# A change to a kernel

A Trainium2 kernel in raw Bass. Each change is traced through the code before it is run; then its result is given, and at the end why.

## The inputs

From the reference program:

~~~python
kernel_name = 'mk_adaln_attn_ffn_d1_seqx_r8_93ae92'
~~~

The reference program's inputs, by name, type and shape:

~~~text
x: float32 [128, 32, 128]
itok_B_0_2: int32 [128]
itok_B_0_63: int32 [128]
L0_cond_W1: float32 [128, 32]
L0_cond_b1: float32 [32]
L0_cond_v: float32 [32]
L0_attn_W_kv_down: float32 [128, 128]
L0_attn_W_k_up: float32 [128, 128]
L0_attn_W_v_up: float32 [128, 128]
L0_attn_W_q: float32 [128, 128]
L0_attn_W_q_rope: float32 [128, 32]
L0_attn_W_k_rope: float32 [128, 32]
L0_attn_W_o: float32 [128, 128]
L0_cond2_W: float32 [64, 128, 128]
L0_cond2_b: float32 [64, 128]
L0_ffn_gate_w: float32 [64, 128]
L0_ffn_gate_bias: float32 [64]
L0_ffn_We_gate: float32 [64, 128, 64]
L0_ffn_We_up: float32 [64, 128, 64]
L0_ffn_We_down: float32 [64, 64, 128]
L0_ffn_Ws_gate: float32 [128, 64]
L0_ffn_Ws_up: float32 [128, 64]
L0_ffn_Ws_down: float32 [64, 128]
~~~

## The kernel

This version passes the check below. Parts that the changes do not touch are left out, as marked.

~~~python
import numpy as np
import concourse.bass as bass
from concourse import mybir
from concourse.alu_op_type import AluOpType as ALU
from contextlib import ExitStack
F32 = mybir.dt.float32
F32R = mybir.dt.float32r
I32 = mybir.dt.int32
ACT = mybir.ActivationFunctionType
AX = mybir.AxisListType.X
P = 128
D = 128
SEQ = 32
NSEQ = 128
HEADS, HD = 16, 8
ROPE = 32
TOK = 512
NBLK = NSEQ * SEQ // TOK
TILES = TOK // P
SPT = P // SEQ
SPB = TOK // SEQ
CATS = 64
E, F = 64, 64
GROUPS, PER_GROUP, TOP_GROUPS, TOP_K = 8, 8, 4, 8
ROUTE_SCALE = 2.5
NPAIR = E // 2
UNITS = NPAIR + 1
# ... lines 28 to 41 left out
def shape_constants():
# ... lines 43 to 55 left out
    for i, n in enumerate((counts[0] - counts[2], counts[1] - counts[2], counts[2])):
# ... lines 57 to 66 left out
def adaln_attention_moe(nc, x_tok, x_feat, prompt, cats, cond_w, cond_b, weights, consts, gate_bias,
                        we_gate, we_up, we_down, ws_gu, ws_down, out):
    ctx = ExitStack()
    with ctx:
# ... lines 71 to 78 left out
        with ExitStack() as early:
            def sb_early(name, shape):
                return early.enter_context(nc.sbuf_tensor(name, shape, F32))
            wg_raw, wu_raw = sb_early("wg_raw", [P, UNITS, P]), sb_early("wu_raw", [P, NPAIR, P])
            wd_raw = sb_early("wd_raw", [P, UNITS, D])
            stats = sb_early("stats", [P, 8, NSEQ // SPT])
            pick = sb_early("pick", [P, 2, 2, P])
            x_early = sb_early("x_early", [P, 6, TOK])
        wg_lo, wu_lo = sb("wg_lo", [P, UNITS, P], F32R), sb("wu_lo", [P, NPAIR, P], F32R)
        wd_lo = sb("wd_lo", [P, UNITS, D], F32R)
        NH = 4
        c_hi1, c_lo1 = sb("c_hi1", [P, TOK], F32R), sb("c_lo1", [P, TOK], F32R)
        hid_hi, hid_lo = sb("hid_hi", [P, NH, TOK], F32R), sb("hid_lo", [P, NH, TOK], F32R)
        wg_hi, wu_hi = sb("wg_hi", [P, UNITS, P], F32R), sb("wu_hi", [P, NPAIR, P], F32R)
        wd_hi = sb("wd_hi", [P, UNITS, D], F32R)
        c_hi0, c_lo0 = sb("c_hi0", [P, TOK], F32R), sb("c_lo0", [P, TOK], F32R)
# ... lines 95 to 98 left out
        cat_row = sb("cat_row", [CATS, NSEQ], I32)
        cat_bias = sb("cat_bias", [P, NSEQ])
        xf = sb("xf", [P, TOK])
        s_t = sb("s_t", [P, NG, TILES * HG * SEQ])
        small = sb("small", [P, 16])
        h_feat = sb("h_feat", [P, TOK])
        q_sb = sb("q_sb", [P, TOK])
        k_blk = sb("k_blk", [P, HG, TOK])
# ... lines 107 to 110 left out
        rope_sum = sb("rope_sum", [2 * ROPE, TOK])
        k_rope = sb("k_rope", [ROPE, TOK])
# ... lines 113 to 117 left out
        x2_next = sb("x2_next", [P, TOK])
        c2_tok = att[:, :, :, :].rearrange("p t h d -> p (t h d)")
        c2 = sb("c2", [P, TOK])
# ... lines 121 to 125 left out
        cw_feat = sb("cw_feat", [2 * E, TOK // 2])
        c_hi, c_lo = [c_hi0, c_hi1], [c_lo0, c_lo1]
        NCW = 4
        cwb = sb("cwb", [P, NCW, TOK])
        hid = sb("hid", [P, NH, TOK])
        y = sb("y", [P, TOK])
        xf_in = [x_early[:, i, :] for i in range(4)] + [cwb[:, i, :] for i in range(4)]
        xt_in = [x_early[:, 4, :], x_early[:, 5, :]] + [xf[:, :]] * (NBLK - 2)
        q_first = x_early[:, 0:NG, :]
        wcat_first = wd_raw[:, NPAIR - SPB:NPAIR, :]
# ... lines 136 to 138 left out
        sel = hid[:, 0:2, :].rearrange(tiles32, l=SEQ)
        pool_act = [s_t[:, 0, :], s_t[:, 1, :], rt[:, :, :].rearrange("p a n -> p (a n)")]
        pt_i = best[:, :, :].rearrange("p a n -> p (a n)")[:, 0:NSEQ // SPT].bitcast(I32)
        cat_table = c2[0:CATS, 0:D]
        onehot = c2[0:CATS, D:D + NSEQ]
        cw_dram = nc.dram_tensor("cw_scratch", [E, NSEQ * SEQ], F32).ap()
        banks = ctx.enter_context(nc.psum_tensor("banks", [P, 8, 512], F32))
# ... lines 146 to 155 stand in the diff
                q_ps rope_ps k_ps k_again_ps q_ready rot_ready rope_summed k_ready v_ps v_ready rope_score_ps rope_mask_ready
                score_tile_ps score_read biased_tile sub_tile prob_tile probT_ps probT_ready av_ps att_ready attT_ps attT_ready
                wo_ps x2_ready c2tok_ps c2tok_ready c2_ps c2_ready gate_ps tanh_gate score_ready biased_ready cw_ready cwT_ps cwT_ready
                dve_chain c_hi_ready c_lo_ready x2_moved gate_done silu_done up_done weighted hid_ready hi_ready
                lo_ready down_done y_ready load_turn""".split():
            S[name] = sem(name)
        w_in = [sem(f"w_in{i}") for i in range(3 * (NPAIR // 8))]
# ... lines 163 to 170 left out
        def steps_in(p, b, last=False):
            if last or b is None:
                return [(p + AHEAD, b)] if b is not None and p + AHEAD < STEPS else []
            return [(p + AHEAD, b)] if p + AHEAD < STEPS else [(p + AHEAD - STEPS, b + 1)]
        def steps_behind(p, b, prev, moved, last=False):
# ... lines 176 to 183 stand in the diff
                for p in range(UNITS):
                    unit(b, p, b % 2, following, b == NBLK - 2, b > 0)
        def slot(b, p):
            return (b * UNITS + p) % NH
        def opening(blk):
            return isinstance(blk, int) and blk == 0
        def gate_bank(p):
            return A0 if p == LENT else U[0] if p == NPAIR else G[p % 2]
        def up_bank(p):
            return A2 if p == LENT else U[p % 2]
        def wait(eng, name, value):
            if not (isinstance(value, int) and value <= 0):
                eng.wait_ge(S[name], value)
# ... lines 197 to 203 stand in the diff
        ROUTE_FULL = {22: [0], 23: [2], 24: [4], 25: [6, 7], 26: [9], 27: [11], 28: [13], 29: [15]}
        ROUTE_HALF = {23: 1, 24: 3, 25: 5, 26: 8, 27: 10, 28: 12, 29: 14}
        WARM_BLANK = 8
        WARM = {12: 1, 13: 1, 14: 1, 15: 1}
        def half_tile(i):
            k, m = divmod(i, 3)
            part = slice(4 * k, 4 * k + 4)
            return tuple(a[:, part, :].rearrange("p a b -> p (a b)")
                         for a in ((wg_hi, wg_lo, wg_raw), (wu_hi, wu_lo, wu_raw), (wd_hi, wd_lo, wd_raw))[m])
        def weight_pair(k, m):
            raw = (wg_raw, wu_raw, wd_raw)[m][:, 8 * k:8 * k + 8, :].rearrange("p a b -> p (a b)")
            return raw, (we_gate, we_up, we_down)[m][:, bass.ts(k, 2 * TOK)]
        block = ctx.enter_context(nc.Block())
        @block.sync
        def _(sp):
            cond = W_COLS["kvT"][0]
            sp.dma_start(w[:, 0:cond], weights[:, 0:cond]).then_inc(S["cond_in"], 16)
            sp.dma_start(xf_in[0], x_feat[:, bass.ts(0, TOK)]).then_inc(S["x_in0"], 16)
# ... lines 222 to 230 stand in the diff
                sp.dma_start(*weight_pair(k, m)).then_inc(w_in[3 * k + m], 16)
            def token_load(i, name):
                sp.dma_start(xt_in[i].rearrange("p (t d) -> p t d", d=D), x_tok[:, bass.ts(i, TILES), :])\
                    .then_inc(S[name], 16)
            kinds = []
            def attention_loads(p, blk):
                if p == 0:
                    wait(sp, "x2_ready", blk)
                    if blk >= 2:
                        sp.wait_ge(S["pooled_ps"], blk + 1)
                    sp.sem_inc(S["load_turn"], 1)
                    sp.dma_start(xf[:, :], x_feat[:, bass.ds(blk * TOK, TOK)]).then_inc(S["res_in"], 16)
                elif p == 7 and blk >= 2:
                    sp.wait_ge(S["rope_summed"], blk + 1)
                    sp.dma_start(k_rope[:, :], rope_sum[ROPE:2 * ROPE, :]).then_inc(S["krope_in"], 16)
                elif p in range(9, 13):
                    if p == 9:
                        kinds.clear()
                    for s in range(4 * (p - 9), 4 * (p - 9) + 4):
                        kinds.append(sp.value_load(cat_row[0:1, bass.ds(blk * SPB + s, 1)], min_val=0, max_val=CATS - 1))
                elif p in range(13, 17):
                    if p == 13 and not opening(blk):
                        sp.wait_ge(S["score_tile_ps"], blk * TILES + TILES)
                    for s in range(4 * (p - 13), 4 * (p - 13) + 4):
                        sp.dma_start((wcat_first if opening(blk) else wcat)[:, s, :], cond_w[bass.ds(kinds[s] * D, D), :]).then_inc(S["wcat_in"], 16)
                elif p == 21 and 0 < blk < NBLK - 1:
                    sp.wait_ge(S["x2_ready"], blk + 1)
                    sp.sem_inc(S["load_turn"], 1)
                    token_load(blk + 1, "xt_in")
# ... lines 260 to 276 stand in the diff
            for p in range(AHEAD):
                attention_loads(p, 1)
            def unit_loads(b, p, par, following, last, prev):
                for step, blk in steps_in(p, following, last):
                    attention_loads(step, blk)
                if p < NPAIR and (prev or p >= 2):
                    if not prev and 2 + NCW <= p < 4 + NCW:
                        sp.wait_ge(S["hid_ready"], p - NCW + 1)
                    else:
                        sp.wait_ge(S["weighted"], b * NPAIR + (NPAIR + p - NCW + 1))
                    if p == (0 if prev else 2):
                        sp.sem_inc(S["load_turn"], 1)
                        sp.wait_ge(S["c2tok_ps"], b + 1)
                        sp.wait_ge(S["cw_stored"], (b + 1) * 32)
                    sp.sem_inc(S["load_turn"], 1)
                    src = cw_dram[2 * p:2 * p + 2, bass.ds(b * TOK, TOK)].unsqueeze(0).to_broadcast([F, 2, TOK])
                    sp.dma_start(cwb[:, p % NCW, :], src).then_inc(cwb_in[p % NCW], 16)
            pipeline(unit_loads)
            sp.wait_ge(S["y_free"], 16 * NBLK + 16)
        @block.scalar
        def _(act):
            def turned_probs(t, blk):
# ... lines 299 to 301 left out
                nc.scalar.copy(pt_sb[:, t % 2, :], ((U[0], A1)[t % 2] if opening(blk) else A1)[:, :]).then_inc(S["probT_ready"], 1)
            def key_masks(heads, blk):
                act.wait_ge(S["k_again_ps" if opening(blk) else "k_ps"], 1 if opening(blk) else blk + 1)
                wait(act, "score_tile_ps", blk * TILES)
                for h in heads:
                    nc.scalar.mul(k_blk[:, h, :], (G[1] if opening(blk) else A1)[:, :], C["head_of_group"][:, h:h + 1]).then_inc(S["k_ready"], 1)
            def pooled_out(i):
# ... lines 309 to 313 left out
                nc.scalar.copy(h_feat[:, :], (A0 if i == 0 else G[1] if i == 1 else A1)[:, :]).then_inc(S["pooled_ready"], 1)
            def attention_step(p, blk):
                if 1 <= p < 5:
                    if p == 1:
# ... lines 318 to 321 left out
                        else:
                            last = nc.scalar.copy(q_sb[:, :], A2[:, :])
# ... lines 324 to 326 left out
                elif 5 <= p < 9:
# ... lines 328 to 330 left out
                    for r in range(HG):
                        src = A0[32 * s:32 * s + 32, :].rearrange("p (t c r d) -> p t c r d", t=TILES, c=NG, r=HG)
                        dst = v_blk[32 * r:32 * r + 32, :, s, :, r * VC:r * VC + HD]
                        last = nc.scalar.copy(dst, src[:, :, :, r, :])
# ... lines 335 to 352 left out
                elif p == 17:
                    act.wait_ge(S["attT_ps"], blk + 1)
                    nc.scalar.copy((y if opening(blk) else att_feat)[:, :], A1[:, :]).then_inc(S["attT_ready"], 1)
                elif p == 19:
                    act.wait_ge(S["c2tok_ps"], blk + 1)
                    nc.scalar.copy(c2_tok, A1[:, :]).then_inc(S["c2tok_ready"], 1)
# ... lines 359 to 368 left out
                elif p == CWT:
                    act.wait_ge(S["cwT_ps"], blk + 1)
                    wait(act, "cw_stored", blk * 32)
                    nc.scalar.copy(cw_feat[:, :], (Y if opening(blk) else A0)[:, 0:TOK // 2]).then_inc(S["cwT_ready"], 1)
                elif p == CWT + 1:
                    dst = cw_dram[:, bass.ds(blk * TOK, TOK)].rearrange("e (u two n) -> e u two n", two=2, n=P)
# ... lines 375 to 378 left out
            def round_input(blk, par):
                if not opening(blk):
                    act.wait_ge(S["gate_done"], (blk - 1) * UNITS + 1)
                act.wait_ge(S["c2_ready"], blk + 1)
                nc.scalar.copy(c_hi[par][:, :], c2[:, :]).then_inc(S["c_hi_ready"], 1)
            def split(i):
                if i < NSPLIT:
                    act.wait_ge(w_in[3 * (i // 6) + i % 3], 16)
# ... lines 387 to 395 stand in the diff
            nc.scalar.activation(small[:, :], small[:, :], ACT.Tanh).then_inc(S["blank"], 1)
            def pool_hidden(g):
                act.wait_ge(S["hidden_ps"], g + 1)
                n = P * (POOLED[g][1] - POOLED[g][0])
                nc.scalar.activation(pool_act[g][:, 0:n], (A0, G[0], U[1])[g][:, 0:n], ACT.Tanh, bias=W["b1"])\
                    .then_inc(S["tanh_done"], 1)
            def pool_exp(g):
                act.wait_ge(S["pool_sub"], g + 1)
                part = pool_p[:, TILES * POOLED[g][0]:TILES * POOLED[g][1], :]
                nc.scalar.activation(part, part, ACT.Exp).then_inc(S["pool_exp"], 1)
# ... lines 406 to 410 left out
            pool_exp(0)
            act.wait_ge(S["proj_in"], 16)
            act.wait_ge(S["fold_ps"], 1)
            nc.scalar.copy(k_w[:, :], A2[:, 0:D])
            nc.scalar.copy(v_w[:, :], A2[:, D:2 * D])
            for i in range(2):
                nc.scalar.copy(rope_w[:, 2 * ROPE * i:2 * ROPE * i + ROPE], W["qr"][:, bass.ts(i, ROPE)])
                last = nc.scalar.copy(rope_w[:, 2 * ROPE * i + ROPE:2 * ROPE * (i + 1)],
                                      A2[:, 2 * D + ROPE * i:2 * D + ROPE * (i + 1)])
# ... lines 420 to 434 stand in the diff
                    act.wait_ge(S["cat_ps"], 1)
# ... lines 436 to 449 stand in the diff
                split(i)
            def silu(b, p):
                act.wait_ge(S["gate_done"], b * UNITS + p + 1)
                if p < NPAIR:
                    dst = hid[:, p, :] if b == 0 and p < 4 else gate_bank(p)[:, :]
                    nc.scalar.activation(dst, gate_bank(p)[:, :], ACT.Silu).then_inc(S["silu_done"], 1)
                else:
                    act.wait_ge(S["lo_ready"], b * UNITS + p - NH + 1)
                    nc.scalar.activation(hid[0:F, slot(b, p), :], gate_bank(p)[0:F, :], ACT.Silu)\
                        .then_inc(S["silu_done"], 1)
            def rounded(b, p):
                act.wait_ge(S["hid_ready"], b * UNITS + p + 1)
                n = P if p < NPAIR else F
                nc.scalar.copy(hid_hi[0:n, slot(b, p), :], hid[0:n, slot(b, p), :]).then_inc(S["hi_ready"], 1)
            def unit(b, p, par, following, last, prev):
# ... lines 465 to 469 left out
                if p == 1 and not prev:
                    silu(b, 2)
                    silu(b, 3)
                    attention_step(CWT, 0)
                    attention_step(CWT + 1, 0)
                if first and p == 3:
                    attention_step(p + AHEAD, 1)
                    steps = []
                if not lent:
                    if p > 0:
                        rounded(b, p - 1)
                    elif prev:
                        rounded(b - 1, UNITS - 1)
                for step, blk in steps:
                    attention_step(step, blk)
# ... lines 485 to 488 left out
                if p == Y_STORED and prev:
                    act.wait_ge(S["y_ready"], b + 1)
                    act.dma_start(out[:, bass.ds(b * TOK - TOK, TOK)], y[:, :]).then_inc(S["y_free"], 16)
                if not prev and p in SPLITS:
                    split(SPLITS[p])
                if p == X2_MOVED:
                    act.wait_ge(S["y_free"], b * 16 + 16)
                    nc.scalar.copy(y[:, :], x2_next[:, :]).then_inc(S["x2_moved"], 1)
            pipeline(unit)
            rounded(NBLK - 1, UNITS - 1)
            act.wait_ge(S["y_ready"], NBLK + 1)
            act.dma_start(out[:, bass.ts(NBLK - 1, TOK)], y[:, :]).then_inc(S["y_free"], 16)
        @block.gpsimd
        def _(pool):
# ... lines 503 to 505 left out
            def attention_step(p, blk):
                if 6 <= p < 10:
                    t = p - 6
                    pool.wait_ge(S["biased_tile"], blk * TILES + t + 1)
                    s = s_t[:, t, :].rearrange("p (h k) -> p h k", k=SEQ)
                    nc.gpsimd.tensor_sub(s, s, head_max[:, t, :].unsqueeze(2).to_broadcast([P, TILES * HG, SEQ]))\
                        .then_inc(S["sub_tile"], 1)
                elif p == 20:
                    pool.wait_ge(S["score_ready"], blk + 1)
                    nc.gpsimd.tensor_add(biased[:, :, :], score[:, :, :],
                                         gbias[:, :].unsqueeze(1).to_broadcast([P, TILES, E])).then_inc(S["biased_ready"], 1)
            def split(i):
                pool.wait_ge(S["split_hi"], i + 1)
                if i < NSPLIT:
                    hi, lo, raw = half_tile(i)
                    nc.gpsimd.tensor_sub(lo, raw, hi.bitcast(F32)).then_inc(S["split_lo"], 1)
                else:
                    nc.gpsimd.tensor_sub(wg_lo[:, NPAIR, :], wg_raw[:, NPAIR, :], wg_hi[:, NPAIR, :].bitcast(F32))
                    nc.gpsimd.tensor_sub(wd_lo[0:F, NPAIR, :], wd_raw[0:F, NPAIR, :],
                                         wd_hi[0:F, NPAIR, :].bitcast(F32)).then_inc(S["split_lo"], 1)
# ... lines 526 to 534 left out
            for u in range(2):
                for i in range(2):
                    pair = C["ident"][:, E * i + 2 * u:E * i + 2 * u + 2].unsqueeze(1).to_broadcast([P, F, 2])
                    last = nc.gpsimd.tensor_copy(pick[:, u, i, :].rearrange("p (f two) -> p f two", two=2), pair)
            last.then_inc(S["pick_ready"], 1)
            rope_add(0)
# ... lines 541 to 547 stand in the diff
            pool.wait_ge(S["cw_ready"], 1)
            for i in range(7, BEFORE_UNITS):
                split(i)
# ... lines 551 to 557 stand in the diff
                for step, blk in steps_behind(p, following, prev, TWO_TILES, last):
                    if step == 1:
                        rope_add(blk)
                    attention_step(step, blk)
            pipeline(unit)
        @block.vector
        def _(dve):
# ... lines 565 to 569 left out
            def rotate(blk):
                ps = G[0] if blk == 1 else A0
                dve.wait_ge(S["rope_ps"], blk + 1)
                for i in range(2):
                    rows = slice(2 * ROPE * i, 2 * ROPE * (i + 1))
                    last = nc.vector.tensor_mul(
                        rot[:, i, :].rearrange("p (s t) -> p s t", t=SEQ),
                        ps[rows, :].rearrange("p (s t) -> p s t", t=SEQ),
                        C["rotary"][rows].unsqueeze(1).to_broadcast([2 * ROPE, SPB, SEQ]))
# ... lines 579 to 584 left out
            def attention_step(p, blk):
                if p == 0:
                    steps[0] = 0
                elif 1 <= p < 5:
# ... lines 589 to 593 left out
                    if h < 2 or blk >= 2:
                        nc.vector.tensor_scalar(k_blk[:, h, :], A1[:, :], C["head_of_group"][:, h:h + 1], None, ALU.mult)\
                            .then_inc(S["k_ready"], 1)
                elif p == 5:
                    dve.wait_ge(S["rope_score_ps"], blk + 1)
                    nc.vector.tensor_add(rope_mask[:, :, :], A2[:, 0:TILES * SEQ].rearrange("p (t k) -> p t k", k=SEQ),
                                         C["causal"].unsqueeze(1).to_broadcast([P, TILES, SEQ]))\
                        .then_inc(S["rope_mask_ready"], 1)
                elif 6 <= p < 10:
# ... lines 603 to 606 left out
                    if opening(blk):
                        s = s_t[:, t, :].rearrange("p (h k) -> p h k", k=SEQ)
                        ps = first_scores[t].rearrange("p (h k) -> p h k", k=SEQ)
                        bias = rope_mask[:, t, :].unsqueeze(1).to_broadcast([P, HEADS, SEQ])
                    else:
                        s = s_t[:, t, :].rearrange("p (t h k) -> p t h k", h=HG, k=SEQ)
                        ps = (A2, A1)[t % 2][:, :].rearrange("p (t h k) -> p t h k", h=HG, k=SEQ)
                        bias = rope_mask[:, :, :].unsqueeze(2).to_broadcast([P, TILES, HG, SEQ])
# ... lines 615 to 618 left out
                elif 13 <= p < 17:
# ... lines 620 to 625 left out
                    nc.vector.tensor_mul(att[:, t, :, :], ps[:, :, 0:HD],
                                         rden[:, t, :].unsqueeze(2).to_broadcast([P, HEADS, HD]))\
                        .then_inc(S["att_ready"], 1)
                elif p == 18:
                    wait(dve, "x2_moved", blk)
                    dve.wait_ge(S["res_in"], 16 * blk + 16)
                    dve.wait_ge(S["wo_ps"], blk + 1)
                    nc.vector.tensor_add(x2_next[:, :], A0[:, :], xf[:, :]).then_inc(S["x2_ready"], 1)
                elif p == 20:
                    dve.wait_ge(S["c2_ps"], blk + 1)
                    nc.vector.tensor_add(c2[:, :].rearrange("p (s t) -> p s t", t=SEQ),
                                         A0[:, :].rearrange("p (s t) -> p s t", t=SEQ),
                                         cat_bias[:, bass.ds(blk * SPB, SPB)].unsqueeze(2).to_broadcast([P, SPB, SEQ]))\
# ... lines 639 to 647 left out
            rest = rt[:, 0, :].rearrange("p (t e) -> p t e", e=E)
# ... lines 649 to 661 left out
            def routing(step, blk):
# ... lines 663 to 688 left out
                elif step == 10:
                    last = nc.vector.tensor_add(flat, flat, group_left.unsqueeze(2).to_broadcast([P, TG, PER_GROUP]))
# ... lines 691 to 693 left out
                elif step == 12:
                    for t in range(TILES):
                        last = nc.vector.match_replace(rest[:, t, :], best[:, t, :], biased[:, t, :], TAKEN)
# ... lines 697 to 700 left out
                elif step == 14:
                    last = nc.vector.tensor_reduce(small[:, 0:TILES], rest, AX, ALU.add)
                elif step == 15:
# ... lines 704 to 706 left out
                    nc.vector.tensor_mul(cw[:, :, :], rest, small[:, 4:4 + TILES].unsqueeze(2)
                                         .to_broadcast([P, TILES, E])).then_inc(S["cw_ready"], 1)
# ... lines 709 to 715 left out
            def setup(ins):
                pool_steps[0] += 1
                ins.then_inc(S["pool_chain"], 1)
                dve.wait_ge(S["pool_chain"], pool_steps[0])
# ... lines 720 to 724 left out
            def over_row(a, g):
                return tiles_of(a, g).unsqueeze(2).to_broadcast([P, TILES * (POOLED[g][1] - POOLED[g][0]), SEQ])
            def select(first, last):
                n = TILES * (last - first)
                return nc.vector.tensor_tensor(
                    sel[:, TILES * first:TILES * last, :], C["side"].unsqueeze(1).to_broadcast([P, n, SEQ]),
                    target[:, TILES * first:TILES * last].unsqueeze(2).to_broadcast([P, n, SEQ]), ALU.is_equal)
            def pool_scores(g):
# ... lines 733 to 735 left out
                setup(nc.vector.scalar_tensor_tensor(
                    part, tiles_of(sel, g), MASKED, (A1, U[0], U[0])[g][:, 0:n].rearrange("p (n l) -> p n l", l=SEQ),
# ... lines 738 to 740 left out
            def pool_weights(g):
                part = tiles_of(pool_p, g)
                dve.wait_ge(S["pool_exp"], g + 1)
# ... lines 744 to 748 left out
            def spread_part(i, s):
# ... lines 750 to 752 left out
                nc.vector.transpose(pool_pt[rows, :, s, :], pool_p[rows, bass.ts(i, TILES), :]).then_inc(S["pool_spread"], 1)
# ... lines 754 to 757 left out
            dve.sem_inc(S["weighted"], NPAIR)
            setup(nc.vector.memset(vrep[:, :, :], 0.0))
            dve.wait_ge(S["cond_in"], 16)
            for t in range(TILES):
                rows = slice(SEQ * t, SEQ * t + SEQ)
                last = nc.vector.tensor_copy(vrep[rows, t, :], W["vcol"][rows].to_broadcast([SEQ, SEQ]))
            last.then_inc(S["vrep_ready"], 1)
# ... lines 765 to 770 left out
            setup(select(0, 1))
            pool_scores(0)
            setup(nc.vector.tensor_scalar(count[0], is_kind[0], C["count"][:, 0:1], C["count"][:, 2:3], ALU.mult, ALU.add))
            setup(nc.vector.scalar_tensor_tensor(count[1], is_kind[1], C["count"][:, 1:2], count[0], ALU.mult, ALU.add))
# ... lines 775 to 781 stand in the diff
            def rest_of_input(blk, par):
                dve.wait_ge(S["c_hi_ready"], blk + 1)
                nc.vector.tensor_sub(c_lo[par][:, :], c2[:, :], c_hi[par][:, :].bitcast(F32)).then_inc(S["c_lo_ready"], 1)
            rotate(0)
            for p in range(UNITS):
                attention_half_step(p, 0)
# ... lines 788 to 798 stand in the diff
                    rest_of_input(0, 0)
                    dve.wait_ge(S["rot_ready"], 2)
                    dve.wait_ge(S["rope_score_ps"], 1)
                    nc.vector.tensor_add(rope_sum[:, :], rot[:, 0, :], rot[:, 1, :]).then_inc(S["rope_summed"], 1)
                    keys_moved(1)
            attention_step(0, 1)
            attention_step(5, 1)
            def total(blk):
                dve.wait_ge(S["down_done"], blk * UNITS + UNITS)
                dve.wait_ge(S["x2_moved"], blk + 1)
                nc.vector.tensor_add(y[:, :], Y[:, :], y[:, :]).then_inc(S["y_ready"], 1)
            def gate_up(p):
                dve.wait_ge(S["silu_done"], p + 1)
                dve.wait_ge(S["up_done"], p + 1)
                nc.vector.tensor_mul(hid[:, p, :], hid[:, p, :], U[p % 2]).then_inc(S["weighted"], 1)
            def unit(b, p, par, following, last, prev):
                now = steps_behind(p, following, prev, TWO_TILES, last)
# ... lines 816 to 818 left out
                dve.wait_ge(S["silu_done"], b * UNITS + p + 1)
                if p < NPAIR and not first:
                    loaded = b * NPAIR // NCW + p // NCW + 1 - (1 if p % NCW < 2 else 0)
                    dve.wait_ge(cwb_in[p % NCW], 16 * loaded)
                    if b * UNITS + p >= NH:
                        dve.wait_ge(S["lo_ready"], b * UNITS + p - NH + 1)
                    nc.vector.tensor_mul(hid[:, slot(b, p), :], gate_bank(p)[:, :], cwb[:, p % NCW, :])\
# ... lines 826 to 828 left out
                if p < NPAIR:
                    dve.wait_ge(S["up_done"], b * NPAIR + p + 1)
                    dve.wait_ge(S["weighted"], (b + 1) * NPAIR + p + 1)
                else:
                    dve.wait_ge(S["down_done"], b * UNITS + p - NH + 1)
                n, up = (P, up_bank(p)[:, :]) if p < NPAIR else (F, gate_bank(p)[F:2 * F, :])
                if first and p < 2:
                    dve.wait_ge(S["cwb_ps"], p + 1)
                    up = first_bank[p]
# ... lines 838 to 840 left out
                nc.vector.tensor_mul(hid[0:n, slot(b, p), :], hid[0:n, slot(b, p), :], up).then_inc(S["hid_ready"], 1)
# ... lines 842 to 846 left out
                for step, blk in now:
                    if step == 0:
                        rotate(blk)
                    attention_step(step, blk)
                    if step == LOW:
# ... lines 852 to 857 stand in the diff
        def _(pe):
            def mm(dst, lhsT, rhs, **k):
                k.setdefault("start", True)
                k.setdefault("stop", True)
                return nc.tensor.matmul(dst, lhsT, rhs, **k)
            def first_products(blk):
# ... lines 864 to 868 left out
                mm(A0[:, :], rope_w[:, :], h_feat[:, :]).then_inc(S["rope_ps"], 1)
                mm(A2[:, :], W["q"], h_feat[:, :]).then_inc(S["q_ps"], 1)
                mm(A1[:, :], k_w[:, :], h_feat[:, :]).then_inc(S["k_ps"], 1)
                if opening(blk):
                    mm(G[1][:, :], k_w[:, :], h_feat[:, :]).then_inc(S["k_again_ps"], 1)
            def value_products(blk):
                pe.wait_ge(S["rot_ready"], blk + 1)
                for t in range(TILES):
                    last = mm(A0[:, bass.ts(t, P)], h_feat[:, bass.ts(t, P)], v_w[:, :])
                last.then_inc(S["v_ps"], 1)
            def attention_step(p, blk):
# ... lines 880 to 884 left out
                elif p == 5:
# ... lines 886 to 892 left out
                    for s in range(SPB):
                        t, r = divmod(s, SPT)
                        last = mm(A2[32 * r:32 * r + 32, bass.ts(t, SEQ)], rope_sum[0:ROPE, bass.ts(s, SEQ)],
                                  k_rope[:, bass.ts(s, SEQ)])
                    last.then_inc(S["rope_score_ps"], 1)
                elif p == 6 and opening(blk):
# ... lines 899 to 901 left out
                    for t in range(TILES):
                        for g in range(NG):
                            for r in range(SPT):
                                tok = bass.ts(t * SPT + r, SEQ)
                                last = mm(first_scores[t][32 * r:32 * r + 32, bass.ts(g, P)], q_first[:, g, tok], k_blk[:, :, tok])
                        last.then_inc(S["score_tile_ps"], 1)
                elif p in (6, 8) and not opening(blk):
                    pair = (p - 6, p - 5)
# ... lines 910 to 917 stand in the diff
                        t, r = divmod(s, SPT)
                        for g in pair:
                            rows = slice(32 * g, 32 * g + 32)
                            last = mm((A2, A1)[g % 2][32 * r:32 * r + 32, bass.ts(t, P)], q_sb[rows, bass.ts(s, SEQ)],
                                      k_blk[rows, :, bass.ts(s, SEQ)], tile_position=(32 * g, 32 * r))
                    last.then_inc(S["score_tile_ps"], 2)
                if 12 <= p < 16:
# ... lines 925 to 934 left out
                    for g in range(NG):
                        probs = s_t[:, t, bass.ts(g, P)] if opening(blk) else s_t[:, g, bass.ts(t, P)]
                        last = nc.tensor.transpose(((U[0], A1)[t % 2] if opening(blk) else A1)[:, bass.ts(g, P)], probs, C["ident"])
                    last.then_inc(S["probT_ps"], 1)
                if 13 <= p < 17:
                    t = p - 13
                    pe.wait_ge(S["probT_ready"], blk * TILES + t + 1)
                    if t == 0:
                        if opening(blk):
                            pe.wait_ge(S["v_ready"], TILES)
                        else:
                            pe.wait_ge(S["weighted"], blk * NPAIR + LENT + 1)
                    elif t == 1 and opening(blk):
                        pe.wait_ge(S["biased_tile"], 1)
                    elif t == 1:
                        pe.wait_ge(S["hid_ready"], (blk - 1) * UNITS + LENT + 1)
                    elif t >= 2:
                        pe.wait_ge(S["att_ready"], blk * TILES + t - 1)
                    for g in range(NG):
                        for r in range(SPT):
                            last = mm((A0, A2)[t % 2][32 * r:32 * r + 32, bass.ts(g, HG * VC)],
                                      pt_sb[:, t % 2, g * P + 32 * r:g * P + 32 * r + 32], v_blk[:, t, r, g, :])
                    last.then_inc(S["av_ps"], 1)
                elif p == 17:
                    pe.wait_ge(S["att_ready"], blk * TILES + TILES)
                    for t in range(TILES):
                        last = nc.tensor.transpose(A1[:, bass.ts(t, P)], att[:, t, :, :].rearrange("p h d -> p (h d)"),
                                                   C["ident"])
                    last.then_inc(S["attT_ps"], 1)
                elif p == 18:
                    pe.wait_ge(S["attT_ready"], blk + 1)
                    mm(A0[:, :], W["o"], (y if opening(blk) else att_feat)[:, :]).then_inc(S["wo_ps"], 1)
                elif p == 19:
                    pe.wait_ge(S["x2_ready"], blk + 1)
                    pe.wait_ge(S["wcat_in"], blk * (16 * SPB) + 16 * SPB)
                    for s in range(SPB):
                        t, r = divmod(s, SPT)
                        last = mm(A1[32 * r:32 * r + 32, bass.ts(t, D)], x2_next[:, bass.ts(s, SEQ)],
# ... lines 973 to 979 left out
                elif p == 21:
                    pe.wait_ge(S["c2_ready"], blk + 1)
                    for t in range(TILES):
                        last = mm(A2[:, bass.ts(t, E)], c2[:, bass.ts(t, P)], W["gate"])
# ... lines 984 to 986 left out
                elif p == CWT:
                    pe.wait_ge(S["cw_ready"], blk + 1)
                    for t in range(0, TILES, 2):
                        last = nc.tensor.transpose((Y if opening(blk) else A0)[:, bass.ts(t // 2, P)], cw[:, t:t + 2, :].rearrange("p t e -> p (t e)"),
# ... lines 991 to 993 left out
            for _ in range(WARM_BLANK):
                mm(U[1][:, 0:P], pool_pt[:, 0, :, :].rearrange("p s j -> p (s j)"), pool_pt[:, 0, :, :].rearrange("p s j -> p (s j)"))
            def warm(n, dst=U[1]):
                for _ in range(n):
                    mm(dst[:, 0:P], C["ident"], C["ident"])
            def pool_hidden(g):
                first, last = POOLED[g]
                pe.wait_ge(S[f"x_in{g}"], 16 * (last - first))
                for i in range(first, last):
                    for t in range(TILES):
                        ins = mm((A0, G[0], U[1])[g][32 * t:32 * t + 32, bass.ts(i - first, P)], W["w1"],
                                 xf_in[i][:, bass.ts(t, P)])
                ins.then_inc(S["hidden_ps"], 1)
            def pool_scores(g):
                n = POOLED[g][1] - POOLED[g][0]
                pe.wait_ge(S["tanh_done"], g + 1)
                dst = (A1, U[0], U[0])[g][:, 0:P * n].rearrange("p (i t l) -> p i t l", t=TILES, l=SEQ)
                hidden = pool_act[g][:, 0:P * n].rearrange("p (i n) -> p i n", n=P)
                for t in range(TILES):
                    for s in range(SPT):
                        last = mm(dst[32 * s:32 * s + 32, :, t, :], vrep[:, t, :], hidden[:, :, bass.ts(s, SEQ)])
                last.then_inc(S["score_ps"], 1)
            def pool_out(i):
                pe.wait_ge(S["pool_spread"], SPT * (i + 1))
# ... lines 1018 to 1025 left out
                dst = A0 if i == 0 else G[1] if i == 1 else A1
                for t in range(TILES):
                    last = mm(dst[:, bass.ts(t, P)], xt_in[i][:, bass.ts(t, D)], pool_pt[:, t, :, :].rearrange("p s j -> p (s j)"))
# ... lines 1029 to 1032 left out
            warm(2)
            pe.wait_ge(S["vrep_ready"], 1)
# ... lines 1035 to 1037 left out
            mm(A2[:, 0:width], W["kvT"], w[:, first:first + width]).then_inc(S["fold_ps"], 1)
            warm(5)
            pool_hidden(1)
            warm(2)
# ... lines 1042 to 1044 left out
            for p in range(CWT):
                if p == 1:
                    pool_scores(1)
                attention_step(p, 0)
                if p == 6:
                    pool_hidden(2)
                elif p == 16:
# ... lines 1052 to 1061 stand in the diff
                    mm(A1[:, :], k_w[:, :], h_feat[:, :]).then_inc(S["k_ps"], 1)
                    pe.wait_ge(S["tanh_gate"], 1)
                    mm(A2[:, :], W["q"], h_feat[:, :]).then_inc(S["q_ps"], 1)
                if p >= 9:
# ... lines 1066 to 1077 stand in the diff
                    last.then_inc(S["cwb_ps"], 1)
            def three(dst, w_hi, w_lo, m_hi, m_lo, first, final):
                mm(dst, w_hi, m_hi, start=first, stop=False)
# ... lines 1081 to 1087 stand in the diff
                if p == 0:
# ... lines 1089 to 1096 stand in the diff
                if p == LENT:
                    if following is not None:
# ... lines 1099 to 1106 stand in the diff
                    .then_inc(S["gate_done"], 1)
            def up(b, p, par, following, prev):
                if p == LENT:
                    if following is not None:
                        pe.wait_ge(S["score_read"], following * TILES + TILES - 1)
                elif b == 0 and p in (2, 3, 4, 5):
                    pe.wait_ge(S["weighted"], NPAIR + p - 1)
                elif p >= 2:
                    pe.wait_ge(S["hid_ready"], b * UNITS + (p - 3 if p == LENT + 2 else p - 1))
                elif p == 0 and prev:
                    pe.wait_ge(S["hid_ready"], b * UNITS)
                three(up_bank(p)[:, :], wu_hi[:, p, :], wu_lo[:, p, :], c_hi[par][:, :], c_lo[par][:, :], True, True)\
                    .then_inc(S["up_done"], 1)
            def unit(b, p, par, following, last, prev):
# ... lines 1121 to 1130 left out
                elif prev:
                    down(b - 1, UNITS + p - NH)
                if p < NPAIR and not ahead:
                    up(b, p, par, following, prev)
                steps = steps_behind(p, following, prev, SECOND_ROUND, last)
# ... lines 1136 to 1138 left out
                elif not prev and p == 1:
                    attention_step(5, 1)
# ... lines 1141 to 1145 left out
                for step, blk in steps:
                    attention_step(step, blk)
            pe.sem_inc(S["y_ready"], 1)
            pipeline(unit)
            for p in range(UNITS - NH, UNITS):
                down(NBLK - 1, p)
def kernel(x, itok_B_0_2, itok_B_0_63, L0_cond_W1, L0_cond_b1, L0_cond_v, L0_attn_W_kv_down, L0_attn_W_k_up,
# ... lines 1153 to 1160 left out
    def experts_in(a):
        a = np.asarray(a).reshape(NPAIR, 2, D, F)
        return np.ascontiguousarray(np.transpose(a, (2, 0, 3, 1)).reshape(D, E * F))
    def experts_out(a):
        a = np.asarray(a).reshape(NPAIR, 2, F, D)
        return np.ascontiguousarray(np.transpose(a, (2, 1, 0, 3)).reshape(2 * F, NPAIR * D))
    tokens = np.asarray(x).reshape(NSEQ * SEQ, D)
    arrays = {
        "x_tok": tokens.reshape(NBLK * TILES, P, D).transpose(1, 0, 2),
        "x_feat": tokens.T,
        "prompt": np.repeat(np.asarray(itok_B_0_2).reshape(NSEQ // SPT, SPT).T, SEQ, axis=0),
        "cats": np.asarray(itok_B_0_63).reshape(1, NSEQ),
        "cond_w": np.asarray(L0_cond2_W).reshape(CATS * D, D),
# ... lines 1174 to 1184 left out
        "ws_down": np.asarray(L0_ffn_Ws_down),
# ... lines 1186 to 1192 left out
    result = nc.dram_tensor("out_feat", (D, NSEQ * SEQ), F32, kind="ExternalOutput").ap()
    adaln_attention_moe(nc, *args, result)
    got = run_bass_kernel_spmd(nc, [feeds], core_ids=[0]).results[0]["out_feat"]
    return np.ascontiguousarray(got.T.reshape(NSEQ, SEQ, D))
~~~

## The check

Each version is built for the chip and then run in the instruction-level simulator with its race detector on. The run must end, and the outputs must be finite and agree with the reference within bounds. A version can fail by a data race, a semaphore race, a deadlock, NaN or inf, wrong values, a read of memory that it has not written, or a refusal by the build. The simulator fills memory that was never written with NaN and refuses most reads of bytes that still belong to an earlier tile.

## Change 1, to the kernel above

~~~diff
--- before.py
+++ after.py
@@ -146,10 +146,10 @@
         A0, A1, A2, G0, G1, U0, U1, Y = [banks[:, i, :] for i in range(8)]
         G, U = [G0, G1], [U0, U1]
         first_scores = [A2, A1, G0, G1]
-        first_bank = [Y, A1]
+        first_bank = [Y, G1]
         S = {}
         for name in """cond_in consts_in proj_in prompt_in cats_in x_in0 x_in1 x_in2 xt_in0 xt_in1 xt_in blank pt_blank
-                vrep_ready onehot_ready pool_chain pool_spread
+                vrep_ready row_in onehot_ready pool_chain pool_spread
                 ws_in split_hi split_lo setup fold_ps folded cat_ps cat_read hidden_ps tanh_done score_ps pool_sub pool_exp
                 pool_prob pooled_ps pooled_ready
                 cwb_ps pick_ready res_in krope_in krope_ready wcat_in cw_stored y_free cwb_in0 cwb_in1 cwb_in2 cwb_in3
@@ -176,8 +176,8 @@
             if not prev and p in moved:
                 return [(step, 1) for step in moved[p]]
             return steps_in(p, b, last)
-        TWO_TILES = {0: [], 1: [6, 7], 2: [], 3: [8, 9], 4: []}
-        SECOND_ROUND = {3: [], 4: [8]}
+        TWO_TILES = {0: [], 1: [7], 2: [], 3: [8, 9], 4: []}
+        SECOND_ROUND = {1: [], 3: [], 4: [8]}
         def pipeline(unit):
             for b in range(NBLK):
                 following = b + 1 if b + 1 < NBLK else None
@@ -197,7 +197,7 @@
         POOLED = [(0, 1), (1, 4), (4, 8)]
         NSPLIT = 24
         BEFORE_UNITS = 8
-        SPLITS = {**{p: p + 2 for p in range(6, 18)}, 24: 20, 25: 21, 26: 22, 27: 23, 28: 24}
+        SPLITS = {p: i for i, p in enumerate((6, 7, 8, 10, 11, 12, 14, 15, 16, 18, 19, 20, 22, 23, 24, 26, 27), BEFORE_UNITS)}
         CHAIN = 21
         CWT = 31
         ROUND, LOW = 22, 30
@@ -222,9 +222,9 @@
             sp.dma_start(pt_i, prompt).then_inc(S["prompt_in"], 16)
             sp.dma_start(w[:, cond:], weights[:, cond:]).then_inc(S["proj_in"], 16)
             sp.dma_start(xt_in[0].rearrange("p (t d) -> p t d", d=D), x_tok[:, 0:TILES, :]).then_inc(S["xt_in0"], 16)
+            sp.dma_start(cat_row[:, :], cats.to_broadcast([CATS, NSEQ])).then_inc(S["row_in"], 16)
             for i in range(1, 4):
                 sp.dma_start(xf_in[i], x_feat[:, bass.ts(i, TOK)]).then_inc(S["x_in1"], 16)
-            sp.dma_start(cat_row[:, :], cats.to_broadcast([CATS, NSEQ])).then_inc(S["cats_in"], 16)
             sp.dma_start(cat_table, cond_b).then_inc(S["cats_in"], 16)
             sp.dma_start(gbias[:, :], gate_bias.to_broadcast([P, E])).then_inc(S["cats_in"], 16)
             def weight_load(k, m):
@@ -260,17 +260,17 @@
             for i in range(4, NBLK):
                 sp.dma_start(xf_in[i], x_feat[:, bass.ts(i, TOK)]).then_inc(S["x_in2"], 16)
             token_load(1, "xt_in1")
-            sp.wait_ge(S["cats_in"], 48)
+            sp.wait_ge(S["row_in"], 16)
             for p in range(9, 17):
                 attention_loads(p, 0)
-            attention_loads(0, 0)
             for m in range(3):
                 weight_load(1, m)
             for k in (2, 3):
                 for m in range(2):
                     weight_load(k, m)
             sp.dma_start(wg_raw[:, NPAIR, :], ws_gu).then_inc(S["ws_in"], 16)
-            sp.dma_start(wd_raw[0:F, NPAIR, :], ws_down).then_inc(S["ws_in"], 16)
+            for i in range(2):
+                sp.dma_start(wd_raw[F * i:F * i + F, NPAIR, :], ws_down).then_inc(S["ws_in"], 16)
             sp.wait_ge(S["c2tok_ps"], 1)
             for k in (2, 3):
                 weight_load(k, 2)
@@ -387,9 +387,9 @@
                     hi, lo, raw = half_tile(i)
                     nc.scalar.copy(hi, raw).then_inc(S["split_hi"], 1)
                 else:
-                    act.wait_ge(S["ws_in"], 32)
+                    act.wait_ge(S["ws_in"], 48)
                     nc.scalar.copy(wg_hi[:, NPAIR, :], wg_raw[:, NPAIR, :])
-                    nc.scalar.copy(wd_hi[0:F, NPAIR, :], wd_raw[0:F, NPAIR, :]).then_inc(S["split_hi"], 1)
+                    nc.scalar.copy(wd_hi[:, NPAIR, :], wd_raw[:, NPAIR, :]).then_inc(S["split_hi"], 1)
             act.dma_start(c[:, :], consts).then_inc(S["consts_in"], 16)
             act.sem_inc(S["y_free"], 16)
             act.wait_ge(S["blank"], 1)
@@ -420,15 +420,15 @@
             last.then_inc(S["folded"], 1)
             pool_hidden(1)
             pooled_out(0)
+            act.dma_start(xf[:, :], x_feat[:, 0:TOK]).then_inc(S["res_in"], 16)
             for p in range(CWT):
                 attention_step(p, 0)
-                if p == 4:
-                    split(0)
-                    split(1)
-                elif p == 8:
+                if p == 8:
                     pool_exp(1)
                 elif p == EXPS:
                     pool_hidden(2)
+                    split(0)
+                    split(1)
                     split(2)
                     split(3)
                 elif p == 17:
@@ -436,14 +436,13 @@
                     nc.scalar.copy(cat_bias[:, :], Y[:, P:2 * P]).then_inc(S["cat_read"], 1)
                     split(4)
                     split(5)
-                elif p == 18:
+                elif p == 19:
                     pooled_out(1)
-                elif p == 19:
                     split(6)
-                    pool_exp(2)
                 elif p == 20:
                     round_input(0, 0)
                 elif p == 21:
+                    pool_exp(2)
                     split(7)
             attention_step(1, 1)
             for i in range(8, BEFORE_UNITS):
@@ -541,7 +540,7 @@
             pool.wait_ge(S["krope_ready"], 1)
             for p in range(UNITS):
                 if p == 20:
-                    pool.wait_ge(S["cats_in"], 48)
+                    pool.wait_ge(S["cats_in"], 32)
                 attention_step(p, 0)
                 if 10 <= p < 17:
                     split(p - 10)
@@ -551,7 +550,10 @@
             def unit(b, p, par, following, last, prev):
                 pool.wait_ge(S["hi_ready"], b * UNITS + p + 1)
                 n = P if p < NPAIR else F
-                nc.gpsimd.tensor_sub(hid_lo[0:n, slot(b, p), :], hid[0:n, slot(b, p), :],
+                if p == NPAIR or (p == 0 and b):
+                    pool.wait_ge(S["lo_ready"], b * UNITS + p)
+                rest = hid_lo[:, slot(b, p), :] if p < NPAIR else hid_hi[F:2 * F, slot(b, p), :]
+                nc.gpsimd.tensor_sub(rest, hid[0:n, slot(b, p), :],
                                      hid_hi[0:n, slot(b, p), :].bitcast(F32)).then_inc(S["lo_ready"], 1)
                 if not prev and p in SPLITS:
                     split(SPLITS[p])
@@ -775,7 +777,7 @@
             pool_weights(0)
             dve.wait_ge(S["pt_blank"], 1)
             spread(0)
-            dve.wait_ge(S["cats_in"], 48)
+            dve.wait_ge(S["row_in"], 16)
             setup(nc.vector.tensor_copy(onehot, cat_row[:, :]))
             nc.vector.tensor_scalar(onehot, onehot, C["index"][0:CATS], None, ALU.is_equal).then_inc(S["onehot_ready"], 1)
             setup(select(1, NBLK))
@@ -788,11 +790,10 @@
                 attention_step(p, 0)
                 if p == 5:
                     pool_scores(1)
-                elif p == 9:
+                elif p == 16:
                     pool_weights(1)
-                elif p == 16:
+                elif p == 18:
                     spread(1)
-                elif p == 18:
                     pool_scores(2)
                 elif p == 20:
                     rotate(1)
@@ -852,6 +853,7 @@
                         rest_of_input(blk, 1 - par)
             gate_up(0)
             gate_up(1)
+            attention_step(6, 1)
             pipeline(unit)
             total(NBLK - 1)
         @block.tensor
@@ -910,8 +912,6 @@
                     if p == 6:
                         pe.wait_ge(S["rope_mask_ready"], blk + 1)
                         pe.wait_ge(S["k_ready"], blk * HG + HG)
-                        if blk == 1:
-                            pe.wait_ge(S["hid_ready"], 2)
                     else:
                         pe.wait_ge(S["score_read"], blk * NG + 2)
                     for s in range(SPB):
@@ -1052,10 +1052,11 @@
                     pool_scores(2)
                 elif p == 9:
                     pe.wait_ge(S["onehot_ready"], 1)
+                    pe.wait_ge(S["cats_in"], 32)
                     mm(Y[:, P:2 * P], cat_table, onehot).then_inc(S["cat_ps"], 1)
-                elif p == 18:
+                elif p == 19:
                     pool_out(1)
-                elif p == 19:
+                elif p == 20:
                     pe.wait_ge(S["pooled_ready"], 2)
                     mm(G[0][:, :], rope_w[:, :], h_feat[:, :]).then_inc(S["rope_ps"], 1)
                 elif p == 21:
@@ -1066,12 +1067,15 @@
                     warm(WARM.get(p, 0), Y)
             def first_weights():
                 pe.wait_ge(S["cat_read"], 1)
-                warm(7, Y)
+                warm(1, Y)
                 attention_step(CWT, 0)
+                attention_step(6, 1)
                 pe.wait_ge(S["cwT_ready"], 1)
                 pe.wait_ge(S["k_ready"], 2 * HG)
                 pe.wait_ge(S["pick_ready"], 1)
                 for u in range(2):
+                    if u == 1:
+                        pe.wait_ge(S["silu_done"], 4)
                     dst = first_bank[u].rearrange("p (u two n) -> p two u n", two=2, n=P)
                     for i in range(2):
                         last = mm(dst[:, i], pick[:, u, i, :], cw_feat[:, :])
@@ -1081,7 +1085,6 @@
                 mm(dst, w_lo, m_hi, start=False, stop=False)
                 return mm(dst, w_hi, m_lo, start=False, stop=final)
             def down(b, p):
-                n = P if p < NPAIR else F
                 pe.wait_ge(S["lo_ready"], b * UNITS + p + 1)
                 if b == 0 and p % 4 == 0:
                     pe.wait_ge(S["split_lo"], 3 * (p // 4) + 3 if p < NPAIR else NSPLIT + 1)
@@ -1089,8 +1092,13 @@
                     if b == 0:
                         pe.wait_ge(S["weighted"], NPAIR + 1)
                     pe.wait_ge(S["y_ready"], b + 1)
-                three(Y[:, :], wd_hi[0:n, p, :], wd_lo[0:n, p, :], hid_hi[0:n, slot(b, p), :], hid_lo[0:n, slot(b, p), :],
-                      p == 0, p == UNITS - 1).then_inc(S["down_done"], 1)
+                if p == NPAIR:
+                    mm(Y[:, :], wd_hi[:, p, :], hid_hi[:, slot(b, p), :], start=False, stop=False)
+                    last = mm(Y[:, :], wd_lo[0:F, p, :], hid_hi[0:F, slot(b, p), :], start=False, stop=True)
+                else:
+                    last = three(Y[:, :], wd_hi[:, p, :], wd_lo[:, p, :], hid_hi[:, slot(b, p), :], hid_lo[:, slot(b, p), :],
+                                 p == 0, False)
+                last.then_inc(S["down_done"], 1)
             def gate(b, p, par, following):
                 if b == 0 and p % 4 == 0:
                     pe.wait_ge(S["split_lo"], 3 * (p // 4) + 2 if p < NPAIR else NSPLIT + 1)
@@ -1099,8 +1107,10 @@
                         pe.wait_ge(S["v_ready"], following * TILES + TILES)
                 elif p == NPAIR:
                     pe.wait_ge(S["hid_ready"], b * UNITS + (p - 1))
-                elif b == 0 and p in (2, 3, 4, 5):
+                elif b == 0 and p in (2, 3, 4):
                     pe.wait_ge(S["silu_done"], p - 1)
+                elif b == 0 and p == 5:
+                    pe.wait_ge(S["hid_ready"], 2)
                 else:
                     pe.wait_ge(S["weighted"], (b + 1) * NPAIR + (p - 3 if p == LENT + 2 else p - 1))
                 three(gate_bank(p)[:, :], wg_hi[:, p, :], wg_lo[:, p, :], c_hi[par][:, :], c_lo[par][:, :], True, True)\
~~~

### Trace

**Step 1. Hunks in order.**
- `first_bank`: the second weight broadcast moves from A1 to G1. New semaphore `row_in`.
- `TWO_TILES[1]`: `[6, 7]` becomes `[7]`. `SECOND_ROUND` gains `1: []`.
- `SPLITS`: 17 positions carrying splits 8..24.
- sync: the `cat_row` load moves earlier and increments `row_in`. `attention_loads(0, 0)` goes. `ws_down` is loaded twice, to partitions 0..63 and 64..127.
- scalar: `ws_in` threshold 48, `wd_hi` copied over 128 rows, the xf load issued here, splits and pool steps reordered.
- gpsimd: `cats_in` 32; the remainder of unit 32 goes to `hid_hi[F:2*F]`; a wait on `lo_ready`.
- vector: `row_in` wait, pool steps reordered, `attention_step(6, 1)` before the pipeline.
- tensor: the `hid_ready` wait leaves step 6; a `cats_in` wait; `attention_step(6, 1)` in `first_weights`; a `silu_done` wait; `down` for unit 32 in two products; gate 5 waits on `hid_ready`.

**Step 2. `first_bank` on G1.** Does the broadcast overwrite a gate product that is still unread? G1 holds gates 1 and 3. Before u == 1, PE waits `silu_done` 4, so silu 0..3 have read their banks. On ACT, `silu(3)` precedes `attention_step(CWT, 0)`, whose `cwT_ready` PE has already awaited, so the new wait adds no cycle. Gate 5 reuses G1 and now waits `hid_ready` 2, which follows the Vector multiply that reads `first_bank[1]`. The call site of `first_weights` is left out; on the printed lines this holds.

**Step 3. `cats_in` and `row_in`.** Increments of `cats_in` are now `cat_table` and `gbias`, 32 in all. The waits at PE p == 9 and Pool p == 20 ask for 32. `cat_row` readers on SP and DVE wait `row_in` 16, given by one DMA. The `cat_table` read is covered by the new PE wait. The counts agree.

**Step 4. `res_in`.** The ACT-queue DMA gives the first 16. The next xf load on SP is `attention_loads(0, 1)`, which waits `x2_ready` 1, and that increment follows DVE's wait `res_in` 16. The two writes are ordered. The removed call also carried a `load_turn` increment; no printed line waits on that semaphore.

**Step 5. `SPLITS`.** Gate 8 needs `split_lo` 8, that is splits 0..7, all done before the units. Gate 12 needs 11, so split 10 at p = 8. Gate 28 needs 23, so split 22 at p = 24. Gate 32 needs 25, so split 24 at p = 27. `down(8)` needs 9, split 8 at p = 6; `down(28)` needs 24, split 23 at p = 26. Every one precedes its use by several units. `ws_in`: one load plus two gives 48, as waited for.

**Step 6. Unit 32 product.** `wd_hi` rows 64..127 now repeat `ws_down`, and `hid_hi` rows 64..127 hold the remainder. The first product therefore gives hi·hi + hi·lo, and the second gives lo·hi, with `start=False` on both. That is the same sum as before. For the slot: DVE waits `down_done` for unit 28 before `hid_ready` of unit 32, so PE has finished with those rows before Pool writes them. The next writer is ACT for unit (b+1, 3); DVE first waits `lo_ready` up to unit (b, 32). The self-waits on `lo_ready` ask only for earlier Pool increments, so they are met.

**Step 7. `TWO_TILES`: who uses it?** Two engines call `steps_behind(p, following, prev, TWO_TILES, last)`: vector and gpsimd. In block 0, p = 1, the old list yielded steps 6 and 7 for block 1 on both. The new list yields only 7.

Vector gets step 6 back through the added `attention_step(6, 1)` before its `pipeline(unit)`. PE gets it in `first_weights`. Does gpsimd get it anywhere?

Pool's step 6 is t = 0: `pool.wait_ge(S["biased_tile"], blk * TILES + t + 1)`, then `tensor_sub(...).then_inc(S["sub_tile"], 1)`. The gpsimd code after its opening `for p in range(UNITS)` is all visible: wait `cw_ready`, splits 7 onward, `unit`, `pipeline(unit)`. The opening loop calls only `attention_step(p, 0)`. Neither gpsimd hunk adds a call for block 1. The left-out lines 526 to 534 stand before `rope_add(0)`, ahead of block 0's own steps, where a wait on block 1's `biased_tile` could not be met.

So for block 1 Pool does t = 1 at p = 1, then t = 2 and t = 3 at p = 3. The subtraction for tile 0 is lost, and its `sub_tile` increment with it.

**Step 8. Counting `sub_tile`.** Block 0 gives 4. Block 1 gives 3, so the count stands at 7 after block 1 instead of 8. The consumer is ACT's exponential in lines 335 to 352, which are left out; the per-tile naming (`sub_tile`, then `prob_tile`) and the `blk * TILES + t + 1` form of its neighbours suggest a final wait of 8 for block 1.

Could another increment fill it? The next is Pool's step 6 for block 2, which waits `biased_tile` 9. That needs DVE's bias step of block 2, after PE's scores of block 2. PE reaches these only after block 1's steps 12 to 19, which need the probabilities that ACT is stuck on. ACT executes in order, so everything behind the wait stops as well. The cycle is closed.

Without the increment, tiles 0 to 2 would pass one increment late or one tile off. An unsubtracted tile 0 normalises to the same softmax, so finite values are not the first symptom; the fourth wait is.

**Step 9. PE step 6 in `first_weights`.** It waits `rope_mask_ready` 2 and `k_ready` 8. The former needs PE's `attention_step(5, 1)` at p == 1, printed just after a gap. Whether the `first_weights` call comes after it stands in left-out lines. If it came before, the result would also be a stall. DVE's new step 6 follows `gate_up(1)`, whose inputs are silu 1 (on ACT, after gate 1) and up 1; gate 1 and up 1 come earlier on PE.

**Step 10. Weighing.** The banks, counts and the merged product hold on the printed lines. The shared table is the fault: removing 6 from `TWO_TILES` takes block 1's first subtraction from gpsimd, with no replacement. It occurs on every schedule, and the forecast is a stall in block 1's attention, with ACT waiting for an eighth `sub_tile`. The remaining doubt is the unseen ACT wait and the smaller chance of another symptom first.

Verdict before the run: it deadlocks (chance of passing: 5 in 100).

### Result

The version produced NaN or inf.

~~~text
NonfiniteError: dt.float32@s_t_set:[[2048, 128], [1, 512]]_acted has 2 nonfinite elements, 0.0030517578125%
~~~

## Trying a fix

Step 7 found it: block 1 never subtracts `head_max` from `s_t[:, 0, :]`. Tile 1 supplies `sub_tile` 5, so the likely exponential of raw tile 0 overflows before any stall. The message's row stride 2048 is four 512-element tiles; 2 of 128 × 512 elements is 0.00305 percent.

~~~diff
--- before.py
+++ after.py
@@ -562,4 +562,5 @@
                         rope_add(blk)
                     attention_step(step, blk)
+            attention_step(6, 1)
             pipeline(unit)
         @block.vector
~~~

Pool again subtracts tile 0 before tile 1, and block 1 brings `sub_tile` to 8. The new wait for `biased_tile` 5 closes no cycle: Vector gives it before its first unit, and Pool's first unit needs that unit's `hid_ready` through ACT anyway. The remaining risk is a second fault later in the change, such as a bank or split order resting on left-out lines, which the early stop could have hidden. Chance of passing: 84 in 100.

The patched version passed the check.

The run confirms that giving Pool its step 6 for block 1 before `pipeline(unit)` is enough for the check; the patched version was not run on a chip. It cures the fault and keeps every line of the change, giving up nothing that the change set out to do. The same call directly after Pool's `split(i)` loop would also serve. The try rightly calls the overflow likely, since ACT's exponential is left out. No run tested the other hunks alone.

## Why change 1 failed

The rule comes from the code: each tile's row maximum must be subtracted before its exponential, and a wait for at least a count cannot tell which tile raised it. Before the change the shared entry `1: [6, 7]` protected block 1, since Pool ran both steps in order and the increment that tile 0 waits for was its own.

The Trainium skill's ScalarE page says that exp overflows far positive, so the same unreduced scores would likely overflow on a chip too; this was not run.

The trace in hindsight. Step 7 found the lost Pool call correctly. Step 8 went wrong in what follows from it: "An unsubtracted tile 0 normalises to the same softmax, so finite values are not the first symptom; the fourth wait is." That holds in exact arithmetic, not in fp32, where exp of an unreduced score can overflow before any division. It was assumed, without a check, that scores stay small; the very presence of `tensor_sub(s, s, head_max...)` shows that the kernel does not rely on this.

Step 8 itself let the early waits pass and put the missing increment at the fourth, so what tile 0 passes with comes before any stall. The forecast in step 10 and the verdict rest on passing over this. The stall may well come later, but no run shows it.

Step 9's doubt about `rope_mask_ready` was not borne out: the patched version keeps that PE order and passes.

To carry over. When a step is taken out of a schedule table that several engines share, check that each engine gets it back. Where one does not, ask first what the consumer computes once a later tile's increment meets its wait, before counting on to a stall.
